# A change to a kernel

A Trainium2 kernel in raw Bass for eight cores. Each change is traced through the code before it is run; then its result is given, and at the end why.

## The inputs

From the reference program:

~~~python
kernel_name = 'mk_hybrid_d1_jaxref_1024_02ed6e'
~~~

The reference program's inputs, by name, type and shape, before any split over the cores:

~~~text
L0_attn_a_x: float32 [16, 2048, 1024]
L0_attn_a_Wq: float32 [1024, 1024]
L0_attn_a_bq: float32 [1024]
L0_attn_a_Wk: float32 [1024, 1024]
L0_attn_a_bk: float32 [1024]
L0_attn_a_Wv: float32 [1024, 1024]
L0_attn_a_bv: float32 [1024]
L0_attn_a_Wo: float32 [1024, 1024]
L0_attn_b_Wq: float32 [1024, 1024]
L0_attn_b_Wk: float32 [1024, 1024]
L0_attn_b_Wv: float32 [1024, 1024]
L0_attn_b_Wo: float32 [1024, 1024]
L0_attn_b_bo: float32 [1024]
L0_ffn_Wp1: float32 [1024, 128]
L0_ffn_bp1: float32 [128]
L0_ffn_Wp2: float32 [128, 8]
L0_ffn_bp2: float32 [8]
L0_ffn_W1: float32 [8, 1024, 2048]
L0_ffn_b1: float32 [8, 2048]
L0_ffn_W2: float32 [8, 2048, 1024]
L0_ffn_b2: float32 [8, 1024]
L0_ffn_Wo: float32 [1024, 1024]
L0_ffn_bo: float32 [1024]
~~~

## The kernel

This version passes the check below. Parts that the changes do not touch are left out, as marked.

~~~python
import numpy as np
from contextlib import ExitStack
import concourse.bass as bass
import concourse.mybir as mybir
from concourse.bass_utils import run_bass_kernel_spmd
from concourse.bass_core_rust import IndirectOffsetOnAxis
F32 = mybir.dt.float32
BF16 = mybir.dt.bfloat16
I32 = mybir.dt.int32
ALU = mybir.AluOpType
AX = mybir.AxisListType
AF = mybir.ActivationFunctionType
B, S, D = 16, 2048, 1024
H, HD = 16, 64
NSEQ = 2
NT = S // 128
NG = S // 512
NCH = D // 128
FF = 2048
NFC = FF // 128
NEXP, NAV = 8, 128
INV_SCALE_A = 1.0 / 32.0
SCALE_B = float(64 ** -0.25)
EPS_LN = 1e-5
EPS_B = 1e-6
TWO_PI_HI = float(np.float32(2 * np.pi))
TWO_PI_LO = float(2 * np.pi - np.float64(np.float32(2 * np.pi)))
KB = 1024
SEMS = (
    "const",
    "frq",
    "tab",
    "sin",
# ... lines 34 to 39 left out
    "tra",
    "trd",
    "wk0", "wk1", "wv0", "wv1", "wq0", "wq1", "wo0", "wo1", "bk", "bq", "bv", "bo",
    "kmm",
    "kev",
# ... lines 45 to 50 stand in the diff
    "qev",
    "qpm",
    "st",
    "ex",
    "pv",
    "nev",
    "nrm",
# ... lines 58 to 93 left out
class Table:
    def __init__(self):
        self.at = {}
        self.n = {}
        self.known = False
    def again(self):
        self.n = {}
        self.known = True
    def N(self, sem, key=None, by=1):
        self.n[sem] = self.n.get(sem, 0) + by
        if key is not None:
            self.at[sem, key] = self.n[sem]
        return by
    def V(self, sem, key):
        return self.at[sem, key] if self.known else self.at.get((sem, key), 1)
    def last(self, sem):
        return self.n[sem]
def emit(nc, T):
    N, V, last = T.N, T.V, T.last
    es = ExitStack()
# ... lines 114 to 119 stand in the diff
        ("abq_fm", [128, NCH]), ("abk_fm", [128, NCH]), ("abv", [1, D]),
        ("bWqT", [D, D]), ("bWkT", [D, D]), ("bWvT", [D, D]), ("bWoT", [D, D]),
        ("bbo", [1, D]),
        ("fWp1", [D, NAV]), ("fbp1", [NAV, 1]), ("fWp2", [NAV, NEXP]), ("fbp2", [1, NEXP]),
        ("fW1", [NEXP * D, FF]), ("fW2", [NEXP * FF, D]),
        ("fb1r", [NEXP * 128, NFC]), ("fb2r", [NEXP * 128, NCH]),
        ("fWo", [D, D]), ("fbo", [1, D]),
    ]:
        dr[name] = nc.dram_tensor(name, shape, F32, kind="ExternalInput")
    sm = {name: es.enter_context(nc.semaphore(name)) for name in SEMS}
    place = [16512]
    def sb(name, shape, dt=F32):
        n = 4 if dt in (F32, I32) else 2
        for k in shape[1:]:
            n *= k
        t = nc.alloc_sbuf_tensor_at(name, shape, dt, offset=place[0])
        place[0] += (n + 31) // 32 * 32
        assert place[0] <= nc.sbuf_usable_end, name
# ... lines 138 to 144 stand in the diff
    grid = sb("grid", [128, NFC])
    lnk = sb("lnk", [128, 1])
    mhalf = sb("mhalf", [128, 2])
    st6 = sb("st6", [128, 8, 2, 6])
# ... lines 149 to 172 stand in the diff
    tqi = sb("t_tqi", [128, 512], I32)
# ... lines 174 to 181 stand in the diff
    wof = sb("wof", [128, NCH, D], BF16)
    h_sb = sb("h_sb", [128, NFC, 512], BF16)
    f_xnT = [sb(f"f_xnT{i}", [128, NCH, 512], BF16) for i in range(2)]
    rs_sb = sb("rs_sb", [128, NCH, 512], BF16)
    f_xt = sb("f_xt", [128, 8, D])
    f_xn = sb("f_xn", [128, 2, D], BF16)
    bo_bc = sb("bo_bc", [128, D])
# ... lines 189 to 194 left out
    b1f = sb("b1f", [128, 2, NFC])
# ... lines 196 to 208 left out
    idxw2 = sb("idxw2", [128, NSEQ, NFC], I32)
    idxb = sb("idxb", [128, NSEQ], I32)
    place[0] = area
    x_q, x_k, x_v, x_o = (sb(nm, [128, NCH, D], BF16) for nm in ("b_wq", "b_wk", "b_wv", "b_wo"))
    b_xt = sb("b_xt", [128, 6, D])
    b_xn = sb("b_xn", [128, 2, D], BF16)
    b_xnT = sb("b_xnT", [128, 2, NCH, 128], BF16)
    qsub = sb("qsub", [128, D])
    eq = sb("eq", [128, 2, D], BF16)
    qn_ = sb("qn_", [128, 2, D], BF16)
    qts = sb("qts", [128, 2, NCH, 128], BF16)
    kmin = sb("kmin", [128, D])
    ek = sb("ek", [128, D], BF16)
    kp = sb("kp", [128, 2, D], BF16)
    vb = sb("vb", [128, 2, D], BF16)
    cn = sb("cn", [128, 2, NCH, 128], BF16)
    af = sb("af", [128, 2, NCH, 128], BF16)
    bbo_bc = sb("bbo_bc", [128, D])
# ... lines 227 to 232 left out
    half = [wide[0][:, 0, :], wide[0][:, 1, :], wide[1][:, 0, :], wide[1][:, 1, :]] + [b[:] for b in bank]
# ... lines 234 to 242 left out
    def all_of(e, n):
        if n >= 0:
            e.wait_ge(sm["res"], V("res", (n, "end")))
    def pool_init(g):
# ... lines 247 to 252 stand in the diff
        p3 = psw[:].rearrange("p (i two) -> p i two", two=2)
        g.affine_select(out=p3[:, :, 0], in_=p3[:, :, 0], compare_op=ALU.not_equal,
                        fill=-1.0, base=-1, pattern=[[-2, 64]], channel_multiplier=1)
        g.affine_select(out=p3[:, :, 1], in_=p3[:, :, 1], compare_op=ALU.not_equal,
# ... lines 257 to 274 stand in the diff
        g.tensor_scalar(rn[:, k % 8, 0:1], mv[:, k % 8, 1:2], EPS_LN, None, ALU.add).then_inc(sm["lnr"], N("lnr"))
        g.wait_ge(sm["lnr"], last("lnr"))
        g.tensor_tensor(rn[:, k % 8, 0:1], rn[:, k % 8, 0:1], mhalf[:, 0:1], ALU.pow).then_inc(sm["lnr"], N("lnr"))
# ... lines 278 to 304 stand in the diff
                for c in range(NCH):
                    pool_cos(g, "qev", (s, "q", g_, c), c, g_)
    def pool_cos(g, sem, key, c, g_):
        g.wait_ge(sm[sem], V(sem, key))
        prev = before_chunk(key, 2)
        if prev:
            g.wait_ge(sm["rope"], V("rope", prev))
        g.tensor_tensor(rt1[:, c % 2, :], raw[:, c % 2, :], cos_t[:, g_ * 512:(g_ + 1) * 512], ALU.mult
                        ).then_inc(sm["pt1"], N("pt1", key))
# ... lines 314 to 316 left out
    def before_chunk(key, by):
        i = CHUNKS.index(key) - by
        return CHUNKS[i] if i >= 0 else None
    def gather(g, n, s, what):
        if what == "w1":
            for c in range(NCH):
                g.indirect_dma_start(w1s[s][:, c, :], None, dr["fW1"][:],
                                     IndirectOffsetOnAxis(idxw1[:, s, c:c + 1], 0)
                                     ).then_inc(sm[f"g1{c}"], N(f"g1{c}", (n, s), 16))
            g.indirect_dma_start(b1f[:, s, :], None, dr["fb1r"][:], IndirectOffsetOnAxis(idxb[:, s:s + 1], 0)
                                 ).then_inc(sm["gb1"], N("gb1", (n, s), 16))
        else:
            for c in range(NFC):
                if c >= 8:
                    g.wait_ge(sm[f"g2{c % 8}"], V(f"g2{c % 8}", (n, s, c - 8)))
                g.indirect_dma_start(w2s[:, c, :], None, dr["fW2"][:],
                                     IndirectOffsetOnAxis(idxw2[:, s, c:c + 1], 0)
                                     ).then_inc(sm[f"g2{c % 8}"], N(f"g2{c % 8}", (n, s, c), 16))
            g.indirect_dma_start(b2f[:, s, :], None, dr["fb2r"][:], IndirectOffsetOnAxis(idxb[:, s:s + 1], 0)
                                 ).then_inc(sm["gb2"], N("gb2", (n, s), 16))
    def pool_ffn(g, n):
        all_of(g, n - 1)
        g.wait_ge(sm["xl"], V("xl", (n, NSEQ - 1)))
        g.memset(ones_f[:], 1.0).then_inc(sm["rpl"], N("rpl", (n, "ones")))
        for k in range(4):
            pool_rstd(g, n, k)
# ... lines 343 to 362 left out
    def pool_attn_b(g, n):
# ... lines 364 to 372 left out
        for j in range(NSEQ * NT):
# ... lines 374 to 384 left out
            g.tensor_tensor(qn_[:, j % 2, :].rearrange("p (h d) -> p h d", h=H),
                            eq[:, j % 2, :].rearrange("p (h d) -> p h d", h=H),
                            sm16[:, :, None].broadcast_to([128, H, HD]), ALU.mult
                            ).then_inc(sm["qn"], N("qn", (n, j)))
            if j + 2 < NSEQ * NT:
                pool_rstd(g, n, j + 2)
# ... lines 391 to 400 left out
    def store_x(sy, n, k, xt, nslot, s, t):
        i = stores[0] % 4
        if stores[0] >= 4:
            sy.wait_ge(sm[f"sd{i}"], last(f"sd{i}"))
        T.at["slot", (n, k)] = i
# ... lines 406 to 408 left out
    def stored(sy, n, k):
        i = T.at["slot", (n, k)]
        sy.wait_ge(sm[f"sd{i}"], V(f"sd{i}", (n, k)))
    def all_stored(sy):
        for i in range(4):
            sy.wait_ge(sm[f"sd{i}"], last(f"sd{i}"))
    def sp_attn_a(sy, n):
        sy.dma_start(bq_c[:], dr["abq_fm"][:]).then_inc(sm["bq"], N("bq", n, 16))
        sy.dma_start(bk_c[:], dr["abk_fm"][:]).then_inc(sm["bk"], N("bk", n, 16))
        for s in range(NSEQ):
            k0 = s * 2 * NT
            for t in range(NT):
                k = k0 + t
                if t > 1:
                    sy.wait_ge(sm["lna"], V("lna", (n, k - 2)))
# ... lines 424 to 429 stand in the diff
                    sy.wait_ge(sm["lna"], V("lna", (n, k - 2)))
                else:
                    sy.wait_ge(sm["res"], V("res", (n, s, t - 2, 1)))
# ... lines 433 to 438 stand in the diff
    def sp_ffn(sy, n):
        all_of(sy, n - 1)
        all_stored(sy)
        for s in range(NSEQ):
            sy.dma_start(xl[:, s, :], dsrc(n, s)[S - 1:S, :].rearrange("o (c p) -> p (o c)", p=128),
                         allow_slow_non_contiguous=True).then_inc(sm["xl"], N("xl", (n, s), 16))
        sy.dma_start(wp1[:], dr["fWp1"].rearrange("(c p) f -> p c f", p=128)).then_inc(sm["rl0"], N("rl0", n, 16))
        sy.dma_start(bp1[:], dr["fbp1"][:]).then_inc(sm["rl1"], N("rl1", n, 16))
        sy.dma_start(wp2[:], dr["fWp2"][:]).then_inc(sm["rl2"], N("rl2", n, 16))
        sy.dma_start(bp2[:], dr["fbp2"][0:1, :].partition_broadcast(128)).then_inc(sm["rl3"], N("rl3", n, 16))
        sy.dma_start(bo_bc[:], dr["fbo"][0:1, :].partition_broadcast(128)).then_inc(sm["bo3"], N("bo3", n, 16))
# ... lines 450 to 458 left out
    def sp_attn_b(sy, n):
        all_of(sy, n - 1)
        all_stored(sy)
        sy.dma_start(bbo_bc[:], dr["bbo"][0:1, :].partition_broadcast(128)).then_inc(sm["bo"], N("bo", n, 16))
# ... lines 463 to 477 left out
    def pe_flip(t, src, bk, sem, key):
        for c in range(NCH):
            ins = t.transpose(flip(bk)[:, c, :], src[:, c * 128:(c + 1) * 128], ident[:])
        ins.then_inc(sm[sem], N(sem, key))
    def slot_x(s, g_):
        return ring5[(3 * s + g_) % 5]
    def slot_q(s, g_):
        return ring5[(3 * s + 4 + g_) % 5]
    def pe_a_flip(t, n, s, tt):
        k = s * 2 * NT + tt
        t.wait_ge(sm["lna"], V("lna", (n, k)))
        if tt > 1:
            t.wait_ge(sm["tra"], V("tra", (n, s, tt - 2)))
        pe_flip(t, a_xn[:, 0, :], 6 + tt % 2, "tr", (n, s, tt))
    def pe_chunk(t, n, s, kind, g_, c, w, wname):
        key = (s, kind, g_, c)
        prev = before_chunk(key, 2)
        if prev and prev[1:3] in (("k", 0), ("k", 1), ("k", 2), ("k", 3), ("q", 0)):
# ... lines 496 to 502 stand in the diff
    def pe_swap(t, s, kind, g_, c):
        key = (s, kind, g_, c)
        t.wait_ge(sm["kev"], V("kev", key))
        prev = before_chunk(key, 2)
        if prev and prev[1:3] in (("k", 0), ("k", 1), ("k", 2), ("k", 3), ("q", 0)):
# ... lines 508 to 543 stand in the diff
        def scores(i):
            qg, hp, kc = place_of(i)
            if kc == 0 and qg > 0:
                t.wait_ge(sm["rope"], V("rope", (s, "q", qg, hp)))
            for hh in range(2):
                r = slice(hh * 64, hh * 64 + 64)
                ins = t.matmul(wide[i % 2][:, hh, :], k_sb[r, hp, kc * 128:(kc + 1) * 128],
                               slot_q(s, qg)[r, hp, :], start=True, stop=True)
# ... lines 552 to 569 stand in the diff
            return t.matmul(half[bk], slot_q(s, qg)[:, cc, tl * 128:(tl + 1) * 128],
                            w_o[:, cc, hf * 512:(hf + 1) * 512], start=(cc == 0), stop=(cc == NCH - 1))
        def between(i):
            qg, r, kc = place_of(i)
            if kc < 8 and qg + 1 < NG:
                if kc == 0 and not (qg == 0 and r == 0):
                    t.wait_ge(sm["rope"], V("rope", (before_chunk((s, "q", qg + 1, r), 1), "t2")))
                ins = t.matmul(half[6], w_q[:, kc, r * 128:(r + 1) * 128], slot_x(s, qg + 1)[:, kc, :],
                               start=(kc == 0), stop=(kc == NCH - 1))
                if kc == 7:
                    ins.then_inc(sm["qmm"], N("qmm", (s, "q", qg + 1, r)))
            if kc == 12 and qg + 1 < NG:
# ... lines 582 to 584 left out
            if kc >= 8 and qg > 0:
                cc = kc - 8
                if r == 0:
                    t.wait_ge(sm["nrm"], V("nrm", (s, (qg - 1) * 8 + cc)))
                    if cc == 0:
                        for hf in range(2):
                            t.wait_ge(sm[f"wo{hf}"], V(f"wo{hf}", n))
                if cc == 0 and not (qg == 1 and r == 0):
                    u = (qg - 1) * 8 + r - 1
                    t.wait_ge(sm["res"], V("res", (n, s, u // 2, u % 2)))
                ins = out_mm(qg - 1, r, cc, 7)
                if kc == 15:
                    ins.then_inc(sm["om"], N("om", (n, s, (qg - 1) * 4 + r // 2, r % 2)))
        n_st = NG * NCH * NT
        scores(0)
        scores(1)
        for i in range(n_st):
# ... lines 602 to 609 stand in the diff
        for u in range(8):
            if u > 0:
                uu = (NG - 1) * 8 + u - 2
                t.wait_ge(sm["res"], V("res", (n, s, uu // 2, uu % 2)))
            for cc in range(NCH):
                ins = out_mm(NG - 1, u, cc, 6 + u % 2)
            ins.then_inc(sm["om"], N("om", (n, s, (NG - 1) * 4 + u // 2, u % 2)))
    def pe_ffn(t, n):
        all_of(t, n - 1)
        t.wait_ge(sm["xl"], V("xl", (n, NSEQ - 1)))
        t.wait_ge(sm["rpl"], V("rpl", (n, "ones")))
# ... lines 621 to 641 left out
        for G in range(2 * NG):
# ... lines 643 to 645 left out
            for fc in range(NFC):
                if fc > 1 or G > 0:
                    t.wait_ge(sm["hev"], V("hev", (n, G, fc - 2) if fc > 1 else (n, G - 1, NFC - 2 + fc)))
# ... lines 649 to 667 left out
            for u in range(8):
                tl, hf = u // 2, u % 2
# ... lines 670 to 680 left out
    def pe_attn_b(t, n):
# ... lines 682 to 686 left out
        def proj(j, w, wname, b0, sem):
            for hf in range(2):
                for cc in range(NCH):
                    if j == 0 and cc % 4 == 0:
                        t.wait_ge(sm[f"{wname}{cc // 4}"], V(f"{wname}{cc // 4}", n))
# ... lines 692 to 716 left out
        def context(j, b):
# ... lines 718 to 725 left out
            for c in range(NCH):
                ins = t.matmul(C[c // 4][:, c % 4, :], kp[r, j % 2, c * 128:(c + 1) * 128],
                               vb[r, j % 2, c * 128:(c + 1) * 128], start=(u == 0 and c % 4 == 0), stop=True,
                               skip_group_check=True, tile_position=(b * 64, 0))
            ins.then_inc(sm["ctx"], N("ctx", (n, j, b)))
        flip_x(0)
        for j in range(nj + 1):
# ... lines 733 to 738 left out
            if p >= 0:
# ... lines 740 to 744 left out
                for c in range(NCH):
                    ins = t.matmul(ks8[:, c, :], kp[:, p % 2, c * 128:(c + 1) * 128], mask2[:],
                                   start=(c == 0), stop=(c == NCH - 1), skip_group_check=True)
                ins.then_inc(sm["ks"], N("ks", (n, p)))
            if j < nj:
                if j > 1:
                    t.wait_ge(sm["res"], V("res", (n, j - 2, 1)))
                proj(j, x_k, "wk", 6, "bk_")
# ... lines 753 to 755 left out
            if j < nj:
                t.wait_ge(sm["qsm"], V("qsm", (n, j, "sub")))
                proj(j, x_v, "wv", 0, "bv_")
# ... lines 759 to 763 left out
            if p >= 0:
# ... lines 765 to 769 left out
                for hf in range(2):
                    for c in range(NCH):
                        if p == 0 and c % 4 == 0:
                            t.wait_ge(sm[f"wo{c // 4}"], V(f"wo{c // 4}", n))
                        ins = t.matmul(half[6 + hf], af[:, p % 2, c, :], x_o[:, c, hf * 512:(hf + 1) * 512],
                                       start=(c == 0), stop=(c == NCH - 1))
# ... lines 776 to 813 stand in the diff
        for h2 in range(2):
            ins = v.bn_stats(st6[:, k % 8, h2, :], x[:, h2 * 512:(h2 + 1) * 512])
        ins.then_inc(sm["lns"], N("lns"))
        v.wait_ge(sm["lns"], last("lns"))
        v.bn_aggr(mv[:, k % 8, :], st6[:, k % 8, :, :]).then_inc(sm["lns"], N("lns", (n, k)))
    def dve_rotate(v, key, psem, bk, dst):
        s, kind, g_, c = key
        v.wait_ge(sm[psem], V(psem, key))
        v.tensor_tensor(rt2[:, c % 2, :], half[bk], sin_t[:, g_ * 512:(g_ + 1) * 512], ALU.mult
                        ).then_inc(sm["rope"], N("rope", (key, "t2")))
        v.wait_ge(sm["rope"], last("rope"))
        v.wait_ge(sm["pt1"], V("pt1", key))
        v.tensor_tensor(dst, rt1[:, c % 2, :], rt2[:, c % 2, :], ALU.add).then_inc(sm["rope"], N("rope", key))
    def dve_attn_a(v, n, s):
# ... lines 828 to 861 stand in the diff
            if hf == 0:
                v.wait_ge(sm[f"ld{k % 2}"], V(f"ld{k % 2}", (n, k)))
            v.wait_ge(sm["om"], V("om", (n, s, tt, hf)))
            x = a_xt[:, k % 2, hf * 512:(hf + 1) * 512]
            v.tensor_tensor(x, x, half[bk], ALU.add).then_inc(sm["res"], N("res", (n, s, tt, hf)))
        for i in range(NG * NCH + 1):
# ... lines 868 to 873 left out
            if qg + 1 < NG:
                key = (s, "q", qg + 1, r)
                v.wait_ge(sm["qmm"], V("qmm", key))
                if i == 0 and s == 0:
                    v.wait_ge(sm["bq"], V("bq", n))
                prev = before_chunk(key, 2)
                v.wait_ge(sm["pt1"], V("pt1", prev))
                v.tensor_scalar(raw[:, r % 2, :], half[6], bq_c[:, r:r + 1], None, ALU.add
                                ).then_inc(sm["qev"], N("qev", key))
                dve_rotate(v, key, "qpm", 6, slot_q(s, qg + 1)[:, r, :])
        for u in range(8):
            residual((NG - 1) * 8 + u, 6 + u % 2)
        T.at["res", (n, "end")] = last("res")
    def dve_router(v, n):
        def step(ins, key=None):
            ins.then_inc(sm["rdv"], N("rdv", key))
            v.wait_ge(sm["rdv"], last("rdv"))
        v.wait_ge(sm["rpe"], V("rpe", (n, "sum")))
        step(v.reduce_sum(rmean[:], half[0][:, 0:16].rearrange("p (s c) -> p s c", s=NSEQ), axis=AX.X))
        step(v.tensor_scalar_mul(rmean[:], rmean[:], 1.0 / D))
        step(v.tensor_tensor(xl[:], xl[:], rmean[:, :, None].broadcast_to([128, NSEQ, NCH]), ALU.subtract))
        step(v.tensor_mul(xq[:], xl[:], xl[:]), (n, "sq"))
        v.wait_ge(sm["rpe"], V("rpe", (n, "sq")))
        step(v.reduce_sum(rvar[:], half[1][:, 0:16].rearrange("p (s c) -> p s c", s=NSEQ), axis=AX.X))
        step(v.tensor_scalar(rvar[:], rvar[:], 1.0 / D, EPS_LN, ALU.mult, ALU.add), (n, "var"))
# ... lines 899 to 921 left out
    def dve_ffn(v, n):
        def flip_out(k):
            v.wait_ge(sm["tr"], V("tr", (n, k)))
            v.tensor_copy(f_xnT[k // 4 % 2][:, :, k % 4 * 128:(k % 4 + 1) * 128], flip(6 + k % 2)
                          ).then_inc(sm["trd"], N("trd", (n, k)))
# ... lines 927 to 931 left out
        for G in range(2 * NG):
            for tl in range(4):
# ... lines 934 to 937 left out
                v.tensor_scalar_add(r1[:, tl:tl + 1], rn[:, k % 8, 0:1], 1.0).then_inc(sm["prep"], N("prep"))
                v.wait_ge(sm["prep"], last("prep"))
                v.wait_ge(sm["lna"], V("lna", (n, k)))
                v.tensor_scalar(f_xt[:, k % 8, :], f_xt[:, k % 8, :], r1[:, tl:tl + 1], rn[:, k % 8, 1:2],
                                ALU.mult, ALU.add).then_inc(sm["prep"], N("prep", (n, k)))
# ... lines 943 to 953 left out
    def dve_attn_b(v, n):
# ... lines 955 to 959 left out
        def residual(j):
            v.wait_ge(sm["padd"], V("padd", (n, j)))
            for hf in range(2):
                x = b_xt[:, j % 6, hf * 512:(hf + 1) * 512]
                v.wait_ge(sm["om"], V("om", (n, j, hf)))
                v.tensor_tensor(x, x, half[6 + hf], ALU.add).then_inc(sm["res"], N("res", (n, j, hf)))
        for j in range(2):
            dve_stats(v, n, j, b_xt, 6)
        for j in range(nj + 2):
# ... lines 969 to 971 left out
            if 0 <= p < nj:
                if p % NT == 0:
                    v.memset(kk[:, 0, :], EPS_B / SCALE_B).then_inc(sm["ksd"], N("ksd"))
                v.wait_ge(sm["ksd"], last("ksd"))
                v.wait_ge(sm["ks"], V("ks", (n, p)))
                v.tensor_tensor(kk[:, 1, :], kk[:, 0, :], ks8[:, :, 0], ALU.add).then_inc(sm["ksd"], N("ksd"))
                v.wait_ge(sm["ksd"], last("ksd"))
                v.reciprocal(rk[:], kk[:]).then_inc(sm["ksd"], N("ksd"))
                v.wait_ge(sm["ksd"], last("ksd"))
                v.tensor_tensor(kk[:, 0, :], kk[:, 0, :], ks8[:, :, 1], ALU.add
                                ).then_inc(sm["ksd"], N("ksd", (n, p, "rd")))
                v.wait_ge(sm["qt"], V("qt", (n, p)))
                for b in range(2):
                    ins = v.tensor_tensor(qts[:, p % 2, :, b * 64:(b + 1) * 64], flip(5)[:, :, b * 64:(b + 1) * 64],
                                          rk[:, b, :][:, :, None].broadcast_to([128, NCH, 64]), ALU.mult)
                ins.then_inc(sm["qte"], N("qte", (n, p)))
            if j < nj:
                v.wait_ge(sm["bq_"], V("bq_", (n, j, 1)))
                v.reduce_max(mx16[:], qv, axis=AX.X).then_inc(sm["qsm"], N("qsm"))
                v.wait_ge(sm["qsm"], last("qsm"))
                v.tensor_tensor(q3, qv, mx16[:, :, None].broadcast_to([128, H, HD]), ALU.subtract
# ... lines 993 to 1002 left out
                v.wait_ge(sm["qsm"], last("qsm"))
                v.reciprocal(sm16[:], sm16[:]).then_inc(sm["qsm"], N("qsm", (n, j, "rec")))
                v.wait_ge(sm["kex"], V("kex", (n, j)))
                for hf in range(2):
                    sl = slice(hf * 512, (hf + 1) * 512)
                    ins = v.scalar_tensor_tensor(kp[:, j % 2, sl], kps[hf], 0.0, ek[:, sl], ALU.max, ALU.add)
                ins.then_inc(sm["kst"], N("kst", (n, j, "out")))
                if j + 2 < nj:
# ... lines 1011 to 1029 stand in the diff
                     bias=rn[:, k % 8, 1:2], scale=rn[:, k % 8, 0:1]).then_inc(sm["lna"], N("lna", (n, k)))
    def act_attn_a(a, n, s):
        k0 = s * 2 * NT
        def tile(tt):
            if tt > 0:
                a.wait_ge(sm["tr"], V("tr", (n, s, tt - 1)))
            act_ln(a, n, k0 + tt, a_xt, 2, a_xn, 1)
        def flip_out(tt):
            a.wait_ge(sm["tr"], V("tr", (n, s, tt)))
            a.copy(slot_x(s, tt // 4)[:, :, tt % 4 * 128:(tt % 4 + 1) * 128], flip(6 + tt % 2)
                   ).then_inc(sm["tra"], N("tra", (n, s, tt)))
        def chunk(kind, g_, c, bias):
            key = (s, kind, g_, c)
            a.wait_ge(sm["kmm"], V("kmm", key))
            prev = before_chunk(key, 2)
            if prev:
                psem = "pmm" if prev[1] == "k" or prev[2] == 0 else "qpm"
                a.wait_ge(sm[psem], V(psem, prev))
                a.wait_ge(sm["pt1"], V("pt1", prev))
            a.activation(raw[:, c % 2, :], half[c % 2], AF.Identity, bias=bias[:, c:c + 1]
                         ).then_inc(sm["kev"], N("kev", key))
# ... lines 1051 to 1065 stand in the diff
            a.wait_ge(sm["st"], V("st", (s, i)))
            if i >= 4:
                a.wait_ge(sm["pv"], V("pv", (s, i - 4)))
            elif s > 0:
                a.wait_ge(sm["pv"], V("pv", (s - 1, NG * NCH * NT - 4 + i)))
            a.activation(e_sb[:, i % 4, :], wide[i % 2][:].rearrange("p a b -> p (a b)"), AF.Exp, scale=INV_SCALE_A
                         ).then_inc(sm["ex"], N("ex", (s, i)))
    def act_ffn(a, n):
        def tile(k):
            if k > 1:
                a.wait_ge(sm["tr"], V("tr", (n, k - 2)))
            act_ln(a, n, k, f_xt, 8, f_xn, 2)
# ... lines 1078 to 1084 left out
        for G in range(2 * NG):
# ... lines 1086 to 1090 left out
            for fc in range(NFC):
# ... lines 1092 to 1106 left out
    def act_attn_b(a, n):
        nj = NSEQ * NT
        att8 = half[4].rearrange("p (c t) -> p c t", c=NCH)
        def tile(j):
            if j > 1:
                a.wait_ge(sm["tr"], V("tr", (n, j - 2)))
            act_ln(a, n, j, b_xt, 6, b_xn, 2)
        def flip_out(j):
            a.wait_ge(sm["tr"], V("tr", (n, j)))
            if j > 1:
                a.wait_ge(sm["bv_"], V("bv_", (n, j - 2, 1)))
            a.copy(b_xnT[:, j % 2, :, :], flip(5)).then_inc(sm["tra"], N("tra", (n, j)))
        def context_out(j, b):
# ... lines 1120 to 1127 left out
            for hh in range(2):
                r = slice(hh * 64, hh * 64 + 64)
                ins = a.copy(cn[r, b, :, r], wide[1][r, :, :].rearrange("p a (c e) -> p (a c) e", c=4)[:, :, r])
            ins.then_inc(sm["cne"], N("cne", (n, j, b)))
        def attention_out(j, b):
# ... lines 1133 to 1137 left out
            a.copy(af[:, j % 2, :, b * 64:(b + 1) * 64], att8).then_inc(sm["aev"], N("aev", (n, j, b)))
        tile(0)
        tile(1)
        flip_out(0)
        for j in range(nj + 1):
# ... lines 1143 to 1146 left out
            if j < nj:
# ... lines 1148 to 1150 left out
                a.activation(eq[:, j % 2, :], qsub[:], AF.Exp, scale=SCALE_B).then_inc(sm["qex"], N("qex", (n, j)))
# ... lines 1152 to 1154 left out
                a.activation(ek[:], kmin[:], AF.Exp, scale=SCALE_B, bias=lnk[:]).then_inc(sm["kex"], N("kex", (n, j)))
# ... lines 1156 to 1158 left out
                for hf in range(2):
                    a.wait_ge(sm["bv_"], V("bv_", (n, j, hf)))
                    a.copy(vb[:, j % 2, hf * 512:(hf + 1) * 512], half[hf]).then_inc(sm["vcp"], N("vcp", (n, j, hf)))
            if p >= 0:
                attention_out(p, 1)
                if j < nj and j % NT > 0:
                    context_out(j, 0)
            if j + 1 < nj:
                flip_out(j + 1)
# ... lines 1168 to 1174 stand in the diff
        act_attn_b(a, 2)
        act_ffn(a, 3)
    with nc.Block() as block:
        @block.tensor
# ... lines 1179 to 1199 left out
def make_inputs(core, nseq, **w):
    def T(a):
        return np.ascontiguousarray(a.T)
    return {
        "xin": np.ascontiguousarray(w["L0_attn_a_x"][core * nseq:(core + 1) * nseq]).astype(np.float32),
        "aWqT": T(w["L0_attn_a_Wq"]), "aWkT": T(w["L0_attn_a_Wk"]),
        "aWvT": T(w["L0_attn_a_Wv"]), "aWoT": T(w["L0_attn_a_Wo"]),
        "abq_fm": T(w["L0_attn_a_bq"].reshape(NCH, 128)), "abk_fm": T(w["L0_attn_a_bk"].reshape(NCH, 128)),
        "abv": w["L0_attn_a_bv"][None, :],
        "bWqT": T(w["L0_attn_b_Wq"]), "bWkT": T(w["L0_attn_b_Wk"]),
        "bWvT": T(w["L0_attn_b_Wv"]), "bWoT": T(w["L0_attn_b_Wo"]),
# ... lines 1211 to 1228 left out
    for core in range(ncores):
        out[core * NSEQ:(core + 1) * NSEQ] = np.asarray(res.results[core]["yout"]).reshape(NSEQ, S, D)
    return out
~~~

## The check

Each version is built for the chip and then run in the instruction-level simulator with its race detector on. The run must end, and the outputs must be finite and agree with the reference within bounds. A version can fail by a data race, a semaphore race, a deadlock, NaN or inf, wrong values, a read of memory that it has not written, or a refusal by the build. The simulator fills memory that was never written with NaN and refuses most reads of bytes that still belong to an earlier tile. The race detector takes semaphore waits and drains, with what follows from them, as order. Queue order serves between TensorE's matmuls and transposes, except in the row-tile case below; on another engine it does not order a compute instruction's write after an earlier compute instruction's read, whatever the distance. It also counts as data races, when nothing orders them, two engines on one PSUM bank and 32-partition quadrant, reads included; two matmuls from different row tiles of one tiling mode into one bank and quadrant; and two Pool instructions in which different Q7 cores both read or both write the same 16 partitions, the cores being counted from each operand's start partition. A wait on an engine's compute instruction covers its earlier compute instructions. Most reads of SBUF or PSUM bytes last written under another tensor's name are refused, padding included.

## Change 1, to the kernel above

~~~diff
--- before.py
+++ after.py
@@ -45,6 +45,8 @@
     "pmm",
     "pt1",
     "rope",
+    "ones",
+    "wks",
     "vmm",
     "vev",
     "qmm",
@@ -114,6 +116,7 @@
     xin = nc.dram_tensor("xin", [NSEQ, S, D], F32, kind="ExternalInput")
     yout = nc.dram_tensor("yout", [NSEQ, S, D], F32, kind="ExternalOutput")
     xs = nc.dram_tensor("xs", [NSEQ, S, D], F32, kind="Internal")
+    wks = nc.dram_tensor("wks", [128, NCH, D], BF16, kind="Internal")
     dr = {}
     for name, shape in [
         ("aWqT", [D, D]), ("aWkT", [D, D]), ("aWvT", [D, D]), ("aWoT", [D, D]),
@@ -138,7 +141,6 @@
         return t
     ident = sb("ident", [128, 128], BF16)
     psw = sb("psw", [128, 128], BF16)
-    ones_b = sb("ones_b", [128, 64], BF16)
     one1 = sb("one1", [128, 1])
     mask2 = sb("mask2", [128, 2], BF16)
     rev8 = sb("rev8", [128, NEXP])
@@ -149,24 +151,28 @@
     mv = sb("mv", [128, 8, 2])
     rn = sb("rn", [128, 8, 2])
     area = place[0]
-    w_k, w_v, w_q, w_o = (sb(nm, [128, NCH, D], BF16) for nm in ("a_wk", "a_wv", "a_wq", "a_wo"))
+    w_v, w_q, w_o = (sb(nm, [128, NCH, D], BF16) for nm in ("a_wv", "a_wq", "a_wo"))
     k_sb = sb("k_sb", [128, NCH, S], BF16)
-    v_sb = sb("v_sb", [128, NT, D], BF16)
+    v_at = place[0]
+    w_k = sb("a_wk", [128, NCH, D], BF16)
+    place[0] = v_at
+    v_sb = sb("v_sb", [128, NT, NCH, 192], BF16)
     ring5 = [sb(f"ring5_{i}", [128, NCH, 512], BF16) for i in range(5)]
     cos_t = sb("cos_t", [128, S], BF16)
     sin_t = sb("sin_t", [128, S], BF16)
     e_sb = sb("e_sb", [128, 4, 1024], BF16)
-    pv_u = sb("pv_u", [128, 512])
+    pv_x = sb("pv_x", [128, 2, 512])
+    bv_bc = sb("bv_bc", [128, D], BF16)
+    place[0] -= 2 * KB
     pv_s = sb("pv_s", [128, 512])
     raw = sb("raw", [128, 2, 512], BF16)
     rt1 = sb("rt1", [128, 2, 512], BF16)
     rt2 = sb("rt2", [128, 2, 512], BF16)
     a_xt = sb("a_xt", [128, 2, D])
     a_xn = sb("a_xn", [128, 1, D], BF16)
-    bv_bc = sb("bv_bc", [128, D], BF16)
     bq_c = sb("bq_c", [128, NCH])
     bk_c = sb("bk_c", [128, NCH])
-    place[0] = area + 64 * KB
+    place[0] = area + 48 * KB
     pos = sb("t_pos", [128, 512])
     ang = sb("t_ang", [128, 512])
     tq = sb("t_tq", [128, 512])
@@ -174,8 +180,11 @@
     tg1 = sb("t_g1", [128, 512])
     tsh = sb("t_sh", [128, 512])
     tcb = sb("t_cb", [128, 512])
+    tcs = sb("t_cs", [128, 2, 512], BF16)
+    sels = sb("t_sels", [128, NG, 128], BF16)
     frow = sb("t_frow", [1, 128])
     fcol = sb("t_fcol", [128, 1])
+    poff = sb("t_poff", [128, 1])
     place[0] = area
     w1s = [sb(f"w1s{i}", [128, NCH, FF], BF16) for i in range(2)]
     w2s = sb("w2s", [128, NFC, D], BF16)
@@ -247,6 +256,7 @@
         g.memset(ident[:], 0.0).then_inc(sm["const"], N("const"))
         g.memset(psw[:], 0.0).then_inc(sm["const"], N("const"))
         g.memset(mask2[:], 1.0).then_inc(sm["const"], N("const"))
+        g.memset(sels[:], 0.0).then_inc(sm["const"], N("const"))
         g.wait_ge(sm["const"], last("const"))
         g.affine_select(out=ident[:], in_=ident[:], compare_op=ALU.not_equal,
                         fill=1.0, base=0, pattern=[[-1, 128]], channel_multiplier=1)
@@ -257,18 +267,27 @@
                         fill=1.0, base=0, pattern=[[-2, 64]], channel_multiplier=1)
         g.affine_select(out=mask2[:, 0:1], in_=mask2[:, 0:1], compare_op=ALU.is_ge,
                         fill=0.0, base=63, pattern=[[0, 1]], channel_multiplier=-1)
-        g.memset(ones_b[:], 1.0)
+        for b in range(NG):
+            s4 = sels[:, b, :].rearrange("p (h i two) -> p h i two", h=2, two=2)
+            g.affine_select(out=s4, in_=s4, compare_op=ALU.not_equal, fill=1.0, base=-32 * b,
+                            pattern=[[0, 2], [-1, 32], [0, 2]], channel_multiplier=1)
+        g.memset(v_sb[:, 6:, :, 64:128], 1.0)
         g.memset(one1[:], 1.0)
         g.memset(mhalf[:], -0.5)
         g.memset(lnk[:], float(-np.log(SCALE_B)))
         g.iota(pos[:], pattern=[[1, 512]], base=0, channel_multiplier=0, allow_small_or_imprecise_dtypes=True)
         g.iota(rev8[:], pattern=[[-1, NEXP]], base=NEXP, channel_multiplier=0,
                allow_small_or_imprecise_dtypes=True)
-        g.iota(grid[:], pattern=[[128, NFC]], base=0, channel_multiplier=1,
+        ins = g.iota(grid[:], pattern=[[128, NFC]], base=0, channel_multiplier=1,
                allow_small_or_imprecise_dtypes=True)
-        f3 = frow[:].rearrange("p (h i two) -> p h i two", h=2, two=2)
+        ins.then_inc(sm["const"], N("const"))
+        for b in range(NG):
+            g.wait_ge(sm["const"], last("const"))
+            g.memset(poff[32 * b:32 * b + 32, :], float(512 * b)).then_inc(sm["const"], N("const"))
+        g.wait_ge(sm["const"], last("const"))
+        f3 = frow[:].rearrange("p (b i) -> p b i", b=NG)
         for i in range(32):
-            ins = g.memset(f3[:, :, i, :], float(np.float32(10000.0 ** (-i / 32.0))))
+            ins = g.memset(f3[:, :, i], float(np.float32(10000.0 ** (-i / 32.0))))
         ins.then_inc(sm["const"], N("const", "all"))
     def pool_rstd(g, n, k):
         g.wait_ge(sm["lns"], V("lns", (n, k)))
@@ -278,27 +297,30 @@
         g.wait_ge(sm["lnr"], last("lnr"))
         g.tensor_scalar(rn[:, k % 8, 1:2], mv[:, k % 8, 0:1], rn[:, k % 8, 0:1], -1.0, ALU.mult, ALU.mult
                         ).then_inc(sm["lnr"], N("lnr", (n, k)))
-    def load_w(g, n, nm, dst, src):
+    def load_w(g, n, nm, dst, src, key=None):
         for hf in range(2):
             g.dma_start(dst[:, hf * 4:hf * 4 + 4, :],
                         src.rearrange("(c p) j -> p c j", p=128)[:, hf * 4:hf * 4 + 4, :]
-                        ).then_inc(sm[f"{nm}{hf}"], N(f"{nm}{hf}", n, 16))
+                        ).then_inc(sm[f"{nm}{hf}"], N(f"{nm}{hf}", key or n, 16))
     def pool_attn_a(g, n):
-        load_w(g, n, "wk", w_k, dr["aWkT"])
+        load_w(g, n, "wk", w_k, dr["aWkT"], (n, 0))
         load_w(g, n, "wv", w_v, dr["aWvT"])
-        g.dma_start(bv_bc[:], dr["abv"][0:1, :].partition_broadcast(128)).then_inc(sm["bv"], N("bv", n, 16))
         load_w(g, n, "wq", w_q, dr["aWqT"])
         load_w(g, n, "wo", w_o, dr["aWoT"])
         for s in range(NSEQ):
             k0 = s * 2 * NT
+            if s > 0:
+                g.wait_ge(sm["nrm"], V("nrm", (s - 1, NG * NCH - 1)))
+            g.dma_start(bv_bc[:], dr["abv"][0:1, :].partition_broadcast(128)).then_inc(sm["bv"], N("bv", (n, s), 16))
             for tt in range(4):
                 pool_rstd(g, n, k0 + tt)
             for g_ in range(NG):
                 for c in range(NCH):
+                    if g_ + 1 < NG and c % 2 == 1:
+                        pool_rstd(g, n, k0 + (g_ + 1) * 4 + c // 2)
                     pool_cos(g, "kev", (s, "k", g_, c), c, g_)
-                if g_ + 1 < NG:
-                    for tl in range(4):
-                        pool_rstd(g, n, k0 + (g_ + 1) * 4 + tl)
+            g.wait_ge(sm["pmm"], V("pmm", (s, "k", NG - 1, NCH - 1)))
+            g.memset(v_sb[:, 0:6, :, 64:128], 1.0).then_inc(sm["ones"], N("ones", s))
             for c in range(NCH):
                 pool_cos(g, "kev", (s, "q", 0, c), c, 0)
             for g_ in range(1, NG):
@@ -424,6 +446,11 @@
                 elif s > 0:
                     stored(sy, n, k - 2)
                 load_x(sy, n, k, a_xt, 2, s, t)
+            if s == 0:
+                for hf in range(2):
+                    sy.wait_ge(sm[f"wk{hf}"], V(f"wk{hf}", (n, 0)))
+                sy.dma_start(wks[:], w_k[:]).then_inc(sm["wks"], N("wks", n, 16))
+                sy.wait_ge(sm["wks"], V("wks", n))
             for t in range(NT):
                 k = k0 + NT + t
                 if t < 2:
@@ -433,6 +460,11 @@
                     store_x(sy, n, k - 2, a_xt, 2, s, t - 2)
                     stored(sy, n, k - 2)
                 load_x(sy, n, k, a_xt, 2, s, t)
+            if s == 0:
+                sy.wait_ge(sm["pv"], V("pv", (s, NG * NCH * NT - 1)))
+                for hf in range(2):
+                    sy.dma_start(w_k[:, hf * 4:hf * 4 + 4, :], wks[:, hf * 4:hf * 4 + 4, :]
+                                 ).then_inc(sm[f"wk{hf}"], N(f"wk{hf}", (n, 1), 16))
             for t in range(NT - 2, NT):
                 sy.wait_ge(sm["res"], V("res", (n, s, t, 1)))
                 store_x(sy, n, k0 + NT + t, a_xt, 2, s, t)
@@ -496,7 +528,7 @@
             t.wait_ge(sm["kev"], V("kev", prev))
         for cc in range(NCH):
             if c == 0 and cc % 4 == 0:
-                t.wait_ge(sm[f"{wname}{cc // 4}"], V(f"{wname}{cc // 4}", n))
+                t.wait_ge(sm[f"{wname}{cc // 4}"], V(f"{wname}{cc // 4}", (n, s) if wname == "wk" else n))
             ins = t.matmul(half[c % 2], w[:, cc, c * 128:(c + 1) * 128], slot_x(s, g_)[:, cc, :],
                            start=(cc == 0), stop=(cc == NCH - 1))
         ins.then_inc(sm["kmm"], N("kmm", key))
@@ -508,36 +540,46 @@
             t.wait_ge(sm["rope"], V("rope", (prev, "t2")))
         t.matmul(half[2 + c % 2], psw[:], raw[:, c % 2, :], start=True, stop=True
                  ).then_inc(sm["pmm"], N("pmm", key))
+    def pe_tables(t):
+        t.wait_ge(sm["tab"], V("tab", "cos"))
+        t.wait_ge(sm["sin"], V("sin", "sin"))
+        for i in range(2 * NG):
+            if i > 1:
+                t.wait_ge(sm["sin"], V("sin", i - 2))
+            t.matmul(half[4 + i % 2], sels[:, i // 2, :], tcs[:, i % 2, :], start=True, stop=True
+                     ).then_inc(sm["frq"], N("frq", i))
     def pe_attn_a(t, n, s):
         for tt in range(4):
             pe_a_flip(t, n, s, tt)
+        if s == 0:
+            pe_tables(t)
         for g_ in range(NG):
             t.wait_ge(sm["tra"], V("tra", (n, s, g_ * 4 + 3)))
             for c in range(NCH):
                 pe_chunk(t, n, s, "k", g_, c, w_k, "wk")
-                if c > 0:
-                    pe_swap(t, s, "k", g_, c - 1)
-            for u in range(8):
-                tl, hf = u // 2, u % 2
-                i = g_ * 8 + u
-                if i > 1:
-                    t.wait_ge(sm["vev"], V("vev", (s, i - 2)))
-                for cc in range(NCH):
-                    if u < 2 and g_ == 0 and cc % 4 == 0:
-                        t.wait_ge(sm[f"wv{cc // 4}"], V(f"wv{cc // 4}", n))
-                    ins = t.matmul(half[4 + u % 2], slot_x(s, g_)[:, cc, tl * 128:(tl + 1) * 128],
-                                   w_v[:, cc, hf * 512:(hf + 1) * 512], start=(cc == 0), stop=(cc == NCH - 1))
-                ins.then_inc(sm["vmm"], N("vmm", (s, i)))
-                if u == 0:
-                    pe_swap(t, s, "k", g_, NCH - 1)
-                if g_ + 1 < NG and u in (4, 5, 6, 7):
-                    pe_a_flip(t, n, s, (g_ + 1) * 4 + u - 4)
+                if (g_, c) != (0, 0):
+                    pe_swap(t, *before_chunk((s, "k", g_, c), 1))
+                if g_ + 1 < NG and c >= 4:
+                    pe_a_flip(t, n, s, (g_ + 1) * 4 + c - 4)
+        for i in range(NG * 8):
+            g_, tl, hf = i // 8, i // 2 % 4, i % 2
+            if i > 1:
+                t.wait_ge(sm["vev"], V("vev", (s, i - 2)))
+            for cc in range(NCH):
+                if i < 2 and cc % 4 == 0:
+                    t.wait_ge(sm[f"wv{cc // 4}"], V(f"wv{cc // 4}", n))
+                ins = t.matmul(half[4 + hf], slot_x(s, g_)[:, cc, tl * 128:(tl + 1) * 128],
+                               w_v[:, cc, hf * 512:(hf + 1) * 512], start=(cc == 0), stop=(cc == NCH - 1))
+            ins.then_inc(sm["vmm"], N("vmm", (s, i)))
+            if i == 0:
+                pe_swap(t, s, "k", NG - 1, NCH - 1)
         for c in range(NCH):
             pe_chunk(t, n, s, "q", 0, c, w_q, "wq")
             if c > 0:
                 pe_swap(t, s, "q", 0, c - 1)
         pe_swap(t, s, "q", 0, NCH - 1)
         t.wait_ge(sm["vev"], V("vev", (s, NG * 8 - 1)))
+        t.wait_ge(sm["ones"], V("ones", s))
         t.wait_ge(sm["rope"], V("rope", (s, "q", 0, NCH - 1)))
         def place_of(i):
             return i // 128, i // 16 % 8, i % 16
@@ -552,18 +594,11 @@
             ins.then_inc(sm["st"], N("st", (s, i)))
         def values(i):
             qg, hp, kc = place_of(i)
-            if kc == 0 and i > 0:
-                t.wait_ge(sm["nev"], V("nev", (s, i // 16 - 1)))
-            fl = dict(start=(kc == 0), stop=(kc == NT - 1), skip_group_check=True)
             for hh in range(2):
-                r = slice(hh * 64, hh * 64 + 64)
-                h0 = (2 * hp + hh) * 64
-                t.matmul(half[4][r, :], v_sb[:, kc, h0:h0 + 64], e_sb[:, i % 4, hh * 512:(hh + 1) * 512],
-                         tile_position=(0, hh * 64), **fl)
-            for hh in range(2):
-                r = slice(hh * 64, hh * 64 + 64)
-                ins = t.matmul(half[5][r, :], ones_b[:], e_sb[:, i % 4, hh * 512:(hh + 1) * 512],
-                               tile_position=(0, hh * 64), **fl)
+                if kc == 0 and i > 0:
+                    t.wait_ge(sm["nev"], V("nev", (s, i // 16 - 1, hh)))
+                ins = t.matmul(half[4 + hh], v_sb[:, kc, hp, hh * 64:hh * 64 + 128], e_sb[:, i % 4, hh * 512:(hh + 1) * 512],
+                               start=(kc == 0), stop=(kc == NT - 1))
             ins.then_inc(sm["pv"], N("pv", (s, i)))
         def out_mm(qg, u, cc, bk):
             tl, hf = u // 2, u % 2
@@ -602,8 +637,10 @@
             t.wait_ge(sm["ex"], V("ex", (s, i)))
             if i + 2 < n_st:
                 scores(i + 2)
+            if i % 16 == 2:
+                values(i - 2)
             between(i)
-            if i > 0:
+            if i > 0 and i % 16 != 1:
                 values(i - 1)
         values(n_st - 1)
         t.wait_ge(sm["nrm"], V("nrm", (s, NG * NCH - 1)))
@@ -776,38 +813,33 @@
                     ins.then_inc(sm["om"], N("om", (n, p, hf)))
     def pe_program(t):
         t.wait_ge(sm["const"], V("const", "all"))
-        t.matmul(half[0][:, 0:1], frow[:], one1[0:1, :], start=True, stop=True).then_inc(sm["frq"], N("frq"))
-        t.wait_ge(sm["tab"], V("tab", "fcol"))
+        t.matmul(half[0][:, 0:1], frow[:], one1[0:1, :], start=True, stop=True).then_inc(sm["frq"], N("frq", "col"))
         for s in range(NSEQ):
             pe_attn_a(t, 0, s)
         pe_ffn(t, 1)
         pe_attn_b(t, 2)
         pe_ffn(t, 3)
-    def dve_init(v):
+    def dve_tables(v):
         def step(ins, key=None):
             ins.then_inc(sm["tab"], N("tab", key))
             v.wait_ge(sm["tab"], last("tab"))
-        v.wait_ge(sm["const"], V("const", "all"))
-        v.wait_ge(sm["frq"], last("frq") if T.known else 1)
-        step(v.tensor_copy(fcol[:], half[0][:, 0:1]), "fcol")
-        for b in range(NG):
-            sl = slice(b * 512, (b + 1) * 512)
-            step(v.tensor_scalar(ang[:], pos[:], float(b * 512), fcol[:], ALU.add, ALU.mult))
-            step(v.tensor_scalar(tq[:], ang[:], float(1.0 / (2 * np.pi)), 0.5, ALU.mult, ALU.add))
-            step(v.tensor_copy(tqi[:], tq[:]))
-            step(v.tensor_copy(tq[:], tqi[:]))
-            step(v.scalar_tensor_tensor(tcb[:], tq[:], -TWO_PI_HI, ang[:], ALU.mult, ALU.add))
-            for lim, cmp, fix in ((np.pi, ALU.is_gt, ALU.add), (-np.pi, ALU.is_lt, ALU.subtract)):
-                step(v.tensor_single_scalar(tg1[:], tcb[:], float(lim), cmp))
-                step(v.tensor_tensor(tq[:], tq[:], tg1[:], fix))
-            step(v.scalar_tensor_tensor(ang[:], tq[:], -TWO_PI_HI, ang[:], ALU.mult, ALU.add))
-            step(v.tensor_scalar_mul(tq[:], tq[:], -TWO_PI_LO))
-            step(v.tensor_add(ang[:], ang[:], tq[:]))
-            v.tensor_scalar(ang[:], ang[:], float(np.pi), float(-np.pi), ALU.min, ALU.max
-                            ).then_inc(sm["tab"], N("tab", (b, "ang")))
-            v.wait_ge(sm["sin"], V("sin", (b, 1)))
-            step(v.tensor_mul(tcb[:], tsh[:], tsh[:]))
-            step(v.tensor_scalar(cos_t[:, sl], tcb[:], -2.0, 1.0, ALU.mult, ALU.add), (b, "end"))
+        v.wait_ge(sm["frq"], V("frq", "col"))
+        step(v.tensor_copy(fcol[:], half[0][:, 0:1]))
+        step(v.tensor_scalar(ang[:], pos[:], poff[:], fcol[:], ALU.add, ALU.mult))
+        step(v.tensor_scalar(tq[:], ang[:], float(1.0 / (2 * np.pi)), 0.5, ALU.mult, ALU.add))
+        step(v.tensor_copy(tqi[:], tq[:]))
+        step(v.tensor_copy(tq[:], tqi[:]))
+        step(v.scalar_tensor_tensor(tcb[:], tq[:], -TWO_PI_HI, ang[:], ALU.mult, ALU.add))
+        for lim, cmp, fix in ((np.pi, ALU.is_gt, ALU.add), (-np.pi, ALU.is_lt, ALU.subtract)):
+            step(v.tensor_single_scalar(tg1[:], tcb[:], float(lim), cmp))
+            step(v.tensor_tensor(tq[:], tq[:], tg1[:], fix))
+        step(v.scalar_tensor_tensor(ang[:], tq[:], -TWO_PI_HI, ang[:], ALU.mult, ALU.add))
+        step(v.tensor_scalar_mul(tq[:], tq[:], -TWO_PI_LO))
+        step(v.tensor_add(ang[:], ang[:], tq[:]))
+        step(v.tensor_scalar(ang[:], ang[:], float(np.pi), float(-np.pi), ALU.min, ALU.max), "ang")
+        v.wait_ge(sm["sin"], V("sin", "half"))
+        step(v.tensor_mul(tcb[:], tsh[:], tsh[:]))
+        step(v.tensor_scalar(tcs[:, 0, :], tcb[:], -2.0, 1.0, ALU.mult, ALU.add), "cos")
     def dve_stats(v, n, k, xt, nslot):
         x = xt[:, k % nslot, :]
         v.wait_ge(sm[f"ld{k % nslot}"], V(f"ld{k % nslot}", (n, k)))
@@ -828,34 +860,45 @@
         k0 = s * 2 * NT
         for tt in range(4):
             dve_stats(v, n, k0 + tt, a_xt, 2)
+        if s == 0:
+            dve_tables(v)
         for g_ in range(NG):
             sl = slice(g_ * 512, (g_ + 1) * 512)
             for c in range(NCH):
+                if g_ + 1 < NG and c % 2 == 0:
+                    dve_stats(v, n, k0 + (g_ + 1) * 4 + c // 2, a_xt, 2)
+                if s == 0 and g_ == 0 and c == 0:
+                    v.wait_ge(sm["sin"], V("sin", 2 * NG - 1))
                 dve_rotate(v, (s, "k", g_, c), "pmm", 2 + c % 2, k_sb[:, c, sl])
-            for u in range(8):
-                i = g_ * 8 + u
-                if u % 2 == 0 and g_ + 1 < NG:
-                    dve_stats(v, n, k0 + (g_ + 1) * 4 + u // 2, a_xt, 2)
-                v.wait_ge(sm["vmm"], V("vmm", (s, i)))
-                if i == 0 and s == 0:
-                    v.wait_ge(sm["bv"], V("bv", n))
-                hf = u % 2
-                v.tensor_tensor(v_sb[:, g_ * 4 + u // 2, hf * 512:(hf + 1) * 512], half[4 + hf],
-                                bv_bc[:, hf * 512:(hf + 1) * 512], ALU.add).then_inc(sm["vev"], N("vev", (s, i)))
+        for i in range(NG * 8):
+            tt, hf = i // 2, i % 2
+            v.wait_ge(sm["vmm"], V("vmm", (s, i)))
+            if i == 0:
+                v.wait_ge(sm["bv"], V("bv", (n, s)))
+            v.tensor_tensor(v_sb[:, tt, hf * 4:hf * 4 + 4, :].rearrange("p c (b d) -> p c b d", b=3)[:, :, 0:3:2, :],
+                            half[4 + hf].rearrange("p (c b d) -> p c b d", c=4, b=2),
+                            bv_bc[:, hf * 512:(hf + 1) * 512].rearrange("p (c b d) -> p c b d", c=4, b=2),
+                            ALU.add).then_inc(sm["vev"], N("vev", (s, i)))
         for c in range(NCH):
             dve_rotate(v, (s, "q", 0, c), "pmm", 2 + c % 2, slot_q(s, 0)[:, c, :])
         def evict(i):
             v.wait_ge(sm["pv"], V("pv", (s, i * 16 + 15)))
             if i > 0:
                 v.wait_ge(sm["nrm"], V("nrm", (s, i - 1)))
-            v.tensor_copy(pv_s[:], half[5])
-            v.tensor_copy(pv_u[:], half[4]).then_inc(sm["nev"], N("nev", (s, i)))
+            for hh in range(2):
+                v.tensor_copy(pv_x[:, hh, :], half[4 + hh]).then_inc(sm["nev"], N("nev", (s, i, hh)))
         def normalize(i):
+            dst = slot_q(s, i // 8)[:, i % 8, :]
             v.wait_ge(sm["nev"], last("nev"))
+            v.tensor_copy(pv_s[0:64, :], pv_x[64:128, 0, :])
+            v.tensor_copy(pv_s[64:128, :], pv_x[0:64, 1, :]).then_inc(sm["nrm"], N("nrm"))
+            v.wait_ge(sm["nrm"], last("nrm"))
             v.reciprocal(pv_s[:], pv_s[:]).then_inc(sm["nrm"], N("nrm"))
             v.wait_ge(sm["nrm"], last("nrm"))
-            v.tensor_tensor(slot_q(s, i // 8)[:, i % 8, :], pv_u[:], pv_s[:], ALU.mult
-                            ).then_inc(sm["nrm"], N("nrm", (s, i)))
+            for hh in range(2):
+                r = slice(hh * 64, hh * 64 + 64)
+                ins = v.tensor_tensor(dst[r, :], pv_x[r, hh, :], pv_s[r, :], ALU.mult)
+            ins.then_inc(sm["nrm"], N("nrm", (s, i)))
         def residual(u, bk):
             tt, hf = u // 2, u % 2
             k = k0 + NT + tt
@@ -1011,19 +1054,19 @@
                     dve_stats(v, n, j + 2, b_xt, 6)
         T.at["res", (n, "end")] = last("res")
     def dve_program(v):
-        dve_init(v)
         for s in range(NSEQ):
             dve_attn_a(v, 0, s)
         dve_ffn(v, 1)
         dve_attn_b(v, 2)
         dve_ffn(v, 3)
-    def act_init(a):
-        for b in range(NG):
-            a.wait_ge(sm["tab"], V("tab", (b, "ang")))
-            if b > 0:
-                a.wait_ge(sm["tab"], V("tab", (b - 1, "end")))
-            a.activation(tsh[:], ang[:], AF.Sin, scale=0.5).then_inc(sm["sin"], N("sin", (b, 0)))
-            a.activation(sin_t[:, b * 512:(b + 1) * 512], ang[:], AF.Sin).then_inc(sm["sin"], N("sin", (b, 1)))
+    def act_tables(a):
+        a.wait_ge(sm["tab"], V("tab", "ang"))
+        a.activation(tsh[:], ang[:], AF.Sin, scale=0.5).then_inc(sm["sin"], N("sin", "half"))
+        a.activation(tcs[:, 1, :], ang[:], AF.Sin).then_inc(sm["sin"], N("sin", "sin"))
+        for i in range(2 * NG):
+            b, dst = i // 2, (cos_t, sin_t)[i % 2]
+            a.wait_ge(sm["frq"], V("frq", i))
+            a.copy(dst[:, b * 512:(b + 1) * 512], half[4 + i % 2]).then_inc(sm["sin"], N("sin", i))
     def act_ln(a, n, k, xt, nslot, xn, nxn):
         a.wait_ge(sm["lnr"], V("lnr", (n, k)))
         a.activation(xn[:, k % nxn, :], xt[:, k % nslot, :], AF.Identity,
@@ -1051,15 +1094,20 @@
         for tt in range(4):
             tile(tt)
             flip_out(tt)
+        if s == 0:
+            act_tables(a)
         a.wait_ge(sm["bk"], V("bk", n))
         a.wait_ge(sm["bq"], V("bq", n))
         for g_ in range(NG):
             for c in range(NCH):
+                if g_ + 1 < NG and c in (2, 4, 6, 7):
+                    tt = (g_ + 1) * 4 + (c // 2 - 1 if c < 7 else 3)
+                    if tt > (g_ + 1) * 4:
+                        flip_out(tt - 1)
+                    tile(tt)
                 chunk("k", g_, c, bk_c)
             if g_ + 1 < NG:
-                for tl in range(4):
-                    tile((g_ + 1) * 4 + tl)
-                    flip_out((g_ + 1) * 4 + tl)
+                flip_out((g_ + 1) * 4 + 3)
         for c in range(NCH):
             chunk("q", 0, c, bq_c)
         for i in range(NG * NCH * NT):
@@ -1168,7 +1216,6 @@
             if j + 2 < nj:
                 tile(j + 2)
     def act_program(a):
-        act_init(a)
         for s in range(NSEQ):
             act_attn_a(a, 0, s)
         act_ffn(a, 1)
~~~

### Trace

1. Hunks in order.
- Semaphores `ones` and `wks` are added, with a DRAM scratch `wks`. `ones_b` goes.
- `w_k` moves under `v_sb`, which becomes [128,16,8,192]. `pv_x` replaces `pv_u`. `bv_bc` shares bytes with `pv_s`. Table temporaries move to area+48 KiB, with `tcs`, `sels` and `poff` added.
- `pool_init` builds `sels`, `poff`, the ones columns and a new `frow` order.
- `load_w` takes a key, and `bv` is loaded per sequence. Rstd calls are interleaved, and Pool memsets `v_sb[:, 0:6, :, 64:128]`.
- SP saves `w_k` to `wks` and reloads it for s=1.
- TensorE gets `pe_tables`, a separate V loop, one value matmul per head and reordered `values`.
- VectorE and ScalarE get the matching tables, evictions, normalize and tile order.

2. Space. From area: w_v/w_q/w_o take 0-48 KiB, k_sb 48-80, w_k 80-96, v_sb 80-128, ring5 to 168, cos/sin to 176, e_sb to 184, pv_x to 188, bv_bc and pv_s both 188-190, raw/rt1/rt2 to 196, a_xt to 204, a_xn to 206, then 64 bytes. The old sum was 64+32+32+40+8+8+4+6+8+2+2 = 206 KiB plus the same 64 bytes. The prefix loses the 128 bytes of `ones_b`: 16512+1248 = 17760, and the end is 17760+210944+64 = 228768, which is 128 lower than in the passing version. It fits.

3. Are the table temporaries safe? Seven of 2 KiB, `tcs` 2 KiB, `sels` 1 KiB and the small ones end near 65.6 KiB, all inside k_sb. The first k_sb write is `dve_rotate` after `v.wait_ge(sm["sin"], V("sin", 2 * NG - 1))`. That increment is ScalarE's last copy, which waited on `frq` 7, the last read of `sels` and `tcs`. Closed.

4. Table values. `frow[b*32+i]` holds frequency i, so `fcol[p]` is frequency p%32 and `poff[p]` is 512*(p//32). `sels[p,b,(h,i,two)]` is 1 where p-i-32b = 0. For b=1, output partition 5 (h=0, i=2) picks p=34: frequency 2, position 512+j. The weights are 0/1 and bf16, so the copy is exact. The `poff` memsets start at partitions 0, 32, 64 and 96, and each is preceded by a `const` wait. VectorE no longer waits on `const`, but `frq` "col" follows TensorE's `const` "all" wait.

5. Does the loss of that wait expose `mhalf`? In `pool_rstd` the pow follows `g.wait_ge(sm["lnr"], last("lnr"))`, a wait on Pool's own later instruction, which covers the memset. Banks 4 and 5, used by `pe_tables`, are reused by the V loop only after TensorE has waited on `kev`, which follows the ScalarE copies.

6. Deadlock in the interleave, g_=0. VectorE stats of tile 4 come before rotate 0, Pool rstd 4 before cos 1, ScalarE tile 4 before chunk 2. TensorE flips tile 4 after chunk 4 and swap 3, which need kev 2 and kev 3. ScalarE flip_out(4) and tile 5 come before chunk 4, needing only kev 3 and earlier. Load 6 needs lna 4 and load 7 needs lna 5, both available by stats at c=4 and c=6. Tile 7 comes before chunk 7: rstd 7 needs cos 6, thus kev 6, already issued. At g_=1, c=0, swap of (0,7) follows the chunk, whose tra 7 follows ScalarE chunk 7. No cycle.

7. The `w_k`/`v_sb` overlay, s=0. `v_sb[:, 0:6]` takes 6*3072 = 18432 bytes, covering all 16384 bytes of `w_k`; `v_sb[:, 6:]` starts at 98 KiB, so the initial ones are clear of it. Readers of `w_k` are the K matmuls and a new DMA:
`sy.dma_start(wks[:], w_k[:]).then_inc(sm["wks"], ...)`.
The writer is Pool: `g.wait_ge(sm["pmm"], V("pmm", (s, "k", NG - 1, NCH - 1)))`, then `g.memset(v_sb[:, 0:6, :, 64:128], 1.0)`. The pmm wait covers TensorE's reads. Does it cover the DMA's read?

8. Follow what pmm (0,k,3,7) implies. TensorE waited on tra of tile 15, hence lna 15, hence ld of tile 15. SP issues the load of tile 15 (t=15) and only then waits `wk0`, `wk1` and issues the `wks` DMA. So the chain reaches an SP instruction before the save, never its completion. The only wait on `wks` is SP's own `sy.wait_ge(sm["wks"], V("wks", n))`. What SP does afterwards is load residual tile k=16, whose `ld` wait on VectorE is in `residual`, after all V evictions. Pool's rstd calls stop at tile 15. No edge leads from the save to the memset.

9. The same holds for VectorE: the V eviction i=0 waits `vmm` (0,0) and `bv`, neither behind the save, and writes `v_sb[:, 0, ...]` over `w_k` bytes. The omitted lines are common to both versions and cannot hold a wait on the new `wks` semaphore. The save moves 2 MiB and may usually finish during the g_=3 chunks, but that is timing, not order. The Trainium skill's DMA page ("DMA: Bandwidth & Descriptors") gives the completion semaphore as the ordering a kernel author has, and here neither writer is behind it. This is a read of SBUF by DMA against unordered writes by Pool and VectorE.

10. The reload. SP waits `pv` (0,511), which follows the `ones` wait and every v_sb read, then writes `w_k`; TensorE waits `wk` key (n,1), value 32 after 16. The first 16 were waited on by SP before, so no semaphore mix-up. In s=1 the memset and evictions follow the K matmuls, and no save is issued there. The ones in tiles 6-15 are never overwritten.

11. `bv_bc` over `pv_s`. At s=0, normalize writes `pv_s` after its own `nev` wait, which covers the earlier evictions that read `bv_bc`. At s=1 the DMA waits `nrm` (0,31), the last read of `pv_s`. Pool has finished its s=0 work, so it does not block.

12. Values. Head 0 uses columns 0:128 (V then ones), head 1 uses 64:192 (ones then V). Normalize takes sums from pv_x[64:128,0] and pv_x[0:64,1] into matching halves; the multiply's two SBUF inputs start in the same quadrant. At i=1 and 17 `values` is skipped; i=2 and 18 do two; `values(511)` ends the loop. ScalarE's exp 20 needs pv 16, issued at i=18, before scores(21) matters. Banks 4 and 5 are separately released by `nev` per hh. These hold.

13. Weighing: layout, tables, interleave and values close. What stays open is the `w_k` save against the ones memset and first V evictions in s=0, unordered on every schedule because no wait exists. Numbers might well come out right, so the race detector should be what stops it. The forecast is a data race.

Verdict before the run: it fails with a data race (chance of passing: 6 in 100).

### Result

The version failed with a data race.

~~~text
RaceCondition: Single-core race (core 0)
WRITE(v_sb_59) without proper synchronization with prior op READ(a_wk_58) that updates wks to 16, but this WRITE only waited on wks >= 0. The prior op is SDMA packets on HWDGE queue of SP (qSPDynamicHW) engines 0,1,2,3,4,5,6,7,8,9,10,11,12,13,14,15 (#18 on engine 0).
Prior Instruction I-31540 :  SP DMACopy out=[dt.bfloat16@wks_set:[[8192, 128], [1, 8192]]] in=[dt.bfloat16@a_wk_58_set:[[8192, 128], [1, 8192]]] queue=qSPDynamicHW mode=Copy oob_is_err=True cce_op=AluOpType.bypass single_packet=False ant_dge_precooked=True  update:S[wks]+=16
Current Instruction I-29976 :  PL Memset out=[dt.bfloat16@v_sb_59_set+64:[[24576, 128], [192, 48], [1, 64]]] mode=Const constant=16256  update:S[ones]++1
~~~

## Why change 1 failed

Another version passed the same check. Against the failing version (the hunks that bear on the fault; 6 others are left out):

~~~diff
--- before.py
+++ after.py
@@ -320,6 +320,8 @@
                         pool_rstd(g, n, k0 + (g_ + 1) * 4 + c // 2)
                     pool_cos(g, "kev", (s, "k", g_, c), c, g_)
             g.wait_ge(sm["pmm"], V("pmm", (s, "k", NG - 1, NCH - 1)))
+            if s == 0:
+                g.wait_ge(sm["wks"], V("wks", n))
             g.memset(v_sb[:, 0:6, :, 64:128], 1.0).then_inc(sm["ones"], N("ones", s))
             for c in range(NCH):
                 pool_cos(g, "kev", (s, "q", 0, c), c, 0)
@@ -875,6 +877,7 @@
             v.wait_ge(sm["vmm"], V("vmm", (s, i)))
             if i == 0:
                 v.wait_ge(sm["bv"], V("bv", (n, s)))
+                v.wait_ge(sm["wks"], V("wks", n))
             v.tensor_tensor(v_sb[:, tt, hf * 4:hf * 4 + 4, :].rearrange("p c (b d) -> p c b d", b=3)[:, :, 0:3:2, :],
                             half[4 + hf].rearrange("p (c b d) -> p c b d", c=4, b=2),
                             bv_bc[:, hf * 512:(hf + 1) * 512].rearrange("p (c b d) -> p c b d", c=4, b=2),
~~~

The error lies in placing `v_sb` over `a_wk` while leaving the save of `w_k` ordered only on SP. `v_sb[:, 0:6]` spans 6*3072 = 18432 bytes per partition and so covers all 16384 of `w_k`.

In s=0, SP issues the load of tile 15, then `sy.dma_start(wks[:], w_k[:])`. The only wait for that save was `sy.wait_ge(sm["wks"], V("wks", n))`, on SP. Pool waits for `pmm` of ("k", 3, 7). That reaches back through `tra`, `lna` and `ld` of tile 15 to an instruction issued before the save. I-29976, the `v_sb` memset, is thus unordered with I-31540's read, which the message states as "only waited on wks >= 0".

The repair's Pool wait on `wks` before the memset removes the reported pair. VectorE's wait before its first V eviction removes the likely second pair, which the message does not name. Both are real cures.

The rule comes from the message and from the Trainium skill's "DMA: Bandwidth & Descriptors", which makes the full completion count the proof that a DMA has finished. A chip has no other order either: a late save would store ones or V values as K weights for s=1. How often that would happen is not run. In the first passing kernel, `w_k` and `v_sb` had separate bytes and there was no save.

The trace in hindsight. The forecast was right. Steps 7 to 9 decided it, with step 8 following `pmm` back to the load of tile 15 and finding no edge from the save. Step 10 is false about the reload's semaphore, and step 13 leaves that fault out when it names the save as all that stays open.

Recounted: the area sum is 206 KiB plus 64 bytes, the end is 228768, the save is 2 MiB, and the last `pv` index is 511.

The result settles the Pool memset pair. Step 9's VectorE pair is not named, but the passing version closes it with its own wait. Step 10 called the reuse of `wk0` and `wk1` for the reload sound, with "value 32 after 16". `Table.N` counts in the order in which the code is emitted, over all engines and phases, and `pe_attn_b` also waits on `wk0` and `wk1` for `x_k`. That load converts F32 to BF16, so it must be issued from Pool, though its lines are left out. The message numbers Pool's memset below SP's save, which suggests that Pool is emitted first. The key (0, 0) is then 16, the later `x_k` load is 32 and SP's reload is 48. TensorE in s=1 would wait for 48 while only 32 can have arrived. With SP emitted first, the first load's key would already include the reload, and s=0 would stall. This second fault is inferred from the code: the run stopped at the race without judging it, and the passing version moves the reload to `wr0` and `wr1`. Step 9's remark on left-out lines holds, since `wks` is a new semaphore.

To carry over. When a buffer is laid over one that a DMA still saves, check that every engine writing the new buffer is behind that DMA's completion semaphore. For another engine, a wait on the issuing queue alone, or a chain reaching an instruction issued before the DMA, does not cover its read.
